# A change to a kernel

A Trainium2 kernel in raw Bass. Each change is traced through the code before it is run; then its result is given, and at the end why.

## The inputs

From the reference program:

~~~python
kernel_name = 'mk_vit_tower_d2_tok_img768_r4_2e4bf3'
~~~

The reference program's inputs, by name, type and shape:

~~~text
x: float32 [16, 3, 96, 96]
L0_tok_ln1_g: float32 [768]
L0_tok_ln1_b: float32 [768]
L0_tok_W_lin: float32 [768, 192]
L0_tok_b_lin: float32 [192]
L0_tok_ln2_g: float32 [192]
L0_tok_ln2_b: float32 [192]
L0_tok_pos_embedding: float32 [1, 37, 192]
L0_tok_cls_token: float32 [1, 1, 192]
L0_attn_W_in: float32 [192, 768]
L0_attn_W_x: float32 [384, 128]
L0_attn_W_dt: float32 [384, 384]
L0_attn_b_dt: float32 [384]
L0_attn_A_log: float32 [64]
L0_attn_D: float32 [384]
L0_attn_W_out: float32 [384, 192]
L0_ffn_gate_weight: float32 [8, 192]
L0_ffn_w1: float32 [8, 192, 768]
L0_ffn_b1: float32 [8, 768]
L0_ffn_w2: float32 [8, 768, 192]
L0_ffn_b2: float32 [8, 192]
L1_attn_w_qkv: float32 [192, 576]
L1_attn_w_out: float32 [192, 192]
L1_attn_b_out: float32 [192]
L1_attn_ln_g: float32 [192]
L1_attn_ln_b: float32 [192]
L1_ffn_Wg: float32 [192, 8]
L1_ffn_W1: float32 [8, 192, 384]
L1_ffn_b1: float32 [8, 384]
L1_ffn_W2: float32 [8, 384, 192]
L1_ffn_b2: float32 [8, 192]
~~~

## The kernel

This version passes the check below. Parts that the changes do not touch are left out, as marked.

~~~python
from contextlib import ExitStack
import concourse.bass as bass
from concourse import mybir
ALU = mybir.AluOpType
ACT = mybir.ActivationFunctionType
F32 = mybir.dt.float32
BF16 = mybir.dt.bfloat16
I32 = mybir.dt.int32
AX_X = mybir.AxisListType.X
B, CH, IMG, PATCH = 16, 3, 96, 16
G = IMG // PATCH
N = G * G
T = N + 1
TOK = B * T
D = 192
P = 96
K = D // P
PD = CH * PATCH * PATCH
DI = 2 * D
KI = DI // P
NS = 64
E = 8
NH, HD = 12, 16
HG = 4
NG = NH // HG
# ... lines 26 to 32 stand in the diff
ROW_BLIN, ROW_LN2G, ROW_LN2B, ROW_BDT, ROW_D = 0, 2, 4, 6, 10
ROW_BOUT, ROW_LNG, ROW_LNB, ROW_GW, ROW_CLS, ROW_POS = 14, 16, 18, 20, 36, 38
NROWS = ROW_POS + 2 * T
H0, H1 = 768, 384
ROW_B0, ROW_B1 = 0, E * H0 // 128
NROWS_B = ROW_B1 + E * H1 // 128
# ... lines 39 to 41 left out
def layer_norm_pe(pe, s, x, sq, over, mean_ps, var_ps, pieces):
    for p, (a, b) in enumerate(pieces):
        for k in range(K):
            mm = pe.matmul(mean_ps[p][0:P, 0:b - a], over, x[:, k, a:b], start=(k == 0), stop=(k == K - 1))
        mm.then_inc(s["mean"], 1)
    for p, (a, b) in enumerate(pieces):
        pe.wait_ge(s["squared"], s["base"] + p + 1)
        for k in range(K):
            mm = pe.matmul(var_ps[p][0:P, 0:b - a], over, sq[:, k, a:b], start=(k == 0), stop=(k == K - 1))
        mm.then_inc(s["var"], 1)
# ... lines 52 to 58 left out
def layer_norm_dve(dve, s, x, xc, std, out, mean_ps, pieces):
    for p, (a, b) in enumerate(pieces):
        dve.wait_ge(s["mean"], s["base"] + p + 1)
        dve.tensor_tensor(xc[:, :, a:b], x[:, :, a:b],
                          mean_ps[p][0:P, 0:b - a].unsqueeze(1).to_broadcast([P, K, b - a]),
                          ALU.subtract).then_inc(s["centred"], 1)
    for p, (a, b) in enumerate(pieces):
        dve.wait_ge(s["std"], s["base"] + p + 1)
        dve.reciprocal(std[:, a:b], std[:, a:b]).then_inc(s["rstd"], 1)
        dve.wait_ge(s["rstd"], s["base"] + p + 1)
# ... lines 69 to 75 stand in the diff
        def sb_in(ctx, tag=""):
            return lambda name, shape, dt=F32: ctx.enter_context(nc.sbuf_tensor(tag + name, shape, dt))
        sb = sb_in(whole)
        PS = whole.enter_context(nc.psum_tensor("PS", [128, 8 * BANK], F32))
        def bank(i, n=1):
            return PS[:, i * BANK:(i + n) * BANK]
        h = sb("h", [P, K, TOK])
        ident = sb("ident", [128, 128])
        over = sb("over", [P, P])
        ones = sb("ones", [128, 128])
        eps = sb("eps", [128, 1])
        V = sb("V", [P, NROWS])
        VB = sb("VB", [128, NROWS_B])
        xn = sb("xn", [P, K, TPAD])
        xc = sb("xc", [P, K, TOK])
        sq = sb("sq", [P, K, TOK])
# ... lines 92 to 112 stand in the diff
    NP = B * N
    pieces = ((0, NP // 2), (NP // 2, NP))
    with ExitStack() as ctx:
        sb = sb_in(ctx)
        img = sb("img", [B * G, CH, PATCH, G, PATCH])
        normed = sb("normed", [B * G, G, CH * PATCH, PATCH])
        rows = sb("rows", [NROWS, P])
# ... lines 120 to 123 left out
        stats = sb("stats", [B * G, G, 2, 6])
        mv = sb("mv", [B * G, G, 2])
        rstd1 = sb("rstd1", [B * G, G])
# ... lines 127 to 151 left out
        with nc.Block() as block:
            @block.sync
            def _(sp):
                for c in range(CH):
                    for b in range(B):
                        sp.dma_start(img[b * G:(b + 1) * G, c, :, :, :].rearrange("g p n w -> g (p n w)"),
                                     x_v[b, :, c, :]).then_inc(s_img, 16)
            @block.gpsimd
            def _(pool):
                pool.memset(ident[:, :], 0.0).then_inc(s_const, 1)
                pool.memset(ones[:, :], 1.0).then_inc(s_const, 1)
                pool.memset(over[:, :], 1.0 / D).then_inc(s_const, 1)
                pool.memset(eps[:, :], EPS).then_inc(s_const, 1)
                pool.wait_ge(s_const, 4)
                pool.affine_select(out=ident[:, :], in_=ident[:, :], compare_op=ALU.not_equal, fill=1.0,
                                   base=0, pattern=[[-1, 128]], channel_multiplier=1).then_inc(s_ident, 1)
            @block.scalar
            def _(act):
                for name, row, n in (("L0_tok_b_lin", ROW_BLIN, 2), ("L0_tok_ln2_g", ROW_LN2G, 2),
# ... lines 171 to 173 left out
                    act.dma_start(rows[row:row + n, :], A[name].rearrange("(r p) -> r p", p=P)).then_inc(s_rows, 16)
                act.dma_start(rows[ROW_GW:ROW_GW + 2 * E, :],
                              A["L0_ffn_gate_weight"].rearrange("e (r p) -> (e r) p", p=P)).then_inc(s_rows, 16)
                act.dma_start(rows[ROW_CLS:ROW_CLS + 2, :],
                              A["L0_tok_cls_token"].rearrange("a b (r p) -> (a b r) p", p=P)).then_inc(s_rows, 16)
                act.dma_start(rows[ROW_POS:NROWS, :],
                              A["L0_tok_pos_embedding"].rearrange("a t (r p) -> (a t r) p", p=P)).then_inc(s_rows, 16)
                act.dma_start(rows_b[ROW_B0:ROW_B1, :],
                              A["L0_ffn_b1"].rearrange("e (r p) -> (e r) p", p=128)).then_inc(s_rows, 16)
# ... lines 183 to 213 left out
            def _(pe):
                pe.wait_ge(s_ident, 1)
                pe.wait_ge(s_rows, 13 * 16)
                pe.transpose(bank(7)[0:P, 0:NROWS], rows[:, :], ident[0:NROWS, 0:NROWS]).then_inc(s_vecT, 1)
                pe.transpose(bank(6)[:, 0:NROWS_B], rows_b[:, :], ident[0:NROWS_B, 0:NROWS_B]).then_inc(s_vecT, 1)
# ... lines 219 to 236 left out
                for m in range(K):
                    for p, (a, b) in enumerate(pieces):
                        for j in range(2 * CH):
                            mm = pe.matmul(bank(4 + 2 * m + p)[0:P, 0:b - a], wl[:, j // 2, j % 2, m * P:(m + 1) * P],
                                           xT[:, j, a:b], start=(j == 0), stop=(j == 2 * CH - 1))
                        mm.then_inc(s_lin, 1)
# ... lines 243 to 245 left out
            def _(dve):
                dve.wait_ge(s_img, 16 * CH * B)
# ... lines 248 to 257 left out
                for n in range(G):
                    dve.tensor_scalar(normed[:, n, :, :], flat[:, :, n, :], mv[:, n, 0:1], rstd1[:, n:n + 1],
                                      ALU.subtract, ALU.mult).then_inc(s_norm, 1)
                dve.wait_ge(s_vecT, 3)
                dve.tensor_copy(V[:, :], bank(7)[0:P, 0:NROWS]).then_inc(s_vec, 1)
# ... lines 263 to 266 left out
                pos = V[:, ROW_POS:NROWS].rearrange("p (t k) -> p k t", k=K)
                dve.tensor_tensor(cp[:, :], V[:, ROW_CLS:ROW_CLS + K], pos[:, :, 0], ALU.add).then_inc(s_cls, 1)
                dve.wait_ge(s_cls, 1)
                for k in range(K):
                    hv = h[:, k, :].rearrange("p (b t) -> p b t", t=T)
                    dve.tensor_copy(hv[:, :, 0:1], cp[:, k:k + 1].unsqueeze(1).to_broadcast([P, B, 1]))
                    dve.wait_ge(s_aff, k + 1)
                    dve.tensor_tensor(hv[:, :, 1:T], y0[:, k, :].rearrange("p (b t) -> p b t", t=N),
                                      pos[:, k, 1:T].unsqueeze(1).to_broadcast([P, B, N]), ALU.add)
def build_scan_block(nc, A, sem, sb_in, bank, g):
    h, ident, over, ones, eps, V = (g[n] for n in ("h", "ident", "over", "ones", "eps", "V"))
    xn, xc, sq, std = (g[n] for n in ("xn", "xc", "sq", "std"))
    GRP = P // 4
    COLS = GRP * T
    STEPS = DI // 2 // GRP
    ROWS = 2 * 3 * KI
    bc_d = nc.dram_tensor("bc_rows", [B, ROWS, P, T], BF16).ap()
    with ExitStack() as ctx:
        sb = sb_in(ctx)
# ... lines 286 to 295 stand in the diff
            sb2 = sb_in(ctx2)
            w_in = sb2("w_in", [P, K, 2 * DI])
            w_b = sb2("w_b", [P, KI, 2, NS])
            w_c = sb2("w_c", [P, KI, 2, NS])
            w_dt = sb2("w_dt", [P, KI, DI])
            xp = sb2("xp", [P, KI, TOK])
# ... lines 302 to 312 left out
            s_a = sem("a_ready")
            s_cz = sem("c_zeroed")
            s_pj = sem("proj_done")
            s_evd = sem("proj_copied_dve")
            s_eva = sem("proj_copied_act")
# ... lines 318 to 331 left out
            with nc.Block() as block:
                @block.sync
                def _(sp):
                    sp.dma_start(w_in[:, :, :], A["L0_attn_W_in"].rearrange("(k p) d -> p k d", p=P)).then_inc(s_w, 16)
                    sp.dma_start(w_dt[:, :, :], A["L0_attn_W_dt"].rearrange("(k p) d -> p k d", p=P)).then_inc(s_w, 16)
                    wx = A["L0_attn_W_x"].rearrange("(k p) d -> p k d", p=P)
                    for u in range(2):
                        sp.dma_start(w_b[:, :, u, :], wx[:, :, 0:NS]).then_inc(s_w, 16)
                        sp.dma_start(w_c[:, :, u, :], wx[:, :, NS:2 * NS]).then_inc(s_w, 16)
                        sp.dma_start(a_neg[u * NS:(u + 1) * NS, :],
                                     A["L0_attn_A_log"].rearrange("(n a) -> n a", a=1)).then_inc(s_al, 16)
# ... lines 343 to 349 stand in the diff
                    for part in range(3):
                        for half in range(2):
                            sv = sel[:, :, :, half * NS:(half + 1) * NS]
                            pool.affine_select(out=sv, in_=sv, compare_op=ALU.not_equal, fill=1.0,
                                               base=-(part * KI + 2 * half), pattern=[[-3 * KI, 2], [-1, 2], [0, NS]],
                                               channel_multiplier=1).then_inc(s_sel, 1)
                            n += 1
                            pool.wait_ge(s_sel, n)
                    for m in range(KI):
                        pool.wait_ge(s_lo, m + 1)
                        pool.tensor_tensor(dt[:, m, :], e[:, m, :], dt[:, m, :], ALU.subtract).then_inc(s_cor, 1)
                    for m in range(KI):
                        pool.wait_ge(s_hi, KI + m + 1)
                        pool.tensor_tensor(res[1][:, m, :], dtx[:, m, :], parts[:, 1, 0, m, :], ALU.subtract).then_inc(s_r1, 1)
                    for m in range(KI):
                        pool.wait_ge(s_mid, KI + m + 1)
                        pool.tensor_tensor(parts[:, 1, 2, m, :], res[1][:, m, :], parts[:, 1, 1, m, :], ALU.subtract)
                @block.tensor
                def _(pe):
# ... lines 369 to 371 left out
                    def project(grp, lhs, rhs, kk, width):
                        if grp >= 4:
                            if grp - 4 <= 8:
                                pe.wait_ge(s_evd, grp - 3)
                            else:
                                pe.wait_ge(s_eva, grp - 12)
                        o = bank(2 * (grp % 4), 2)
                        for a, b in WIDE:
                            for k in range(kk):
                                mm = pe.matmul(o[0:width, a:b], lhs[:, k, :], rhs[:, k, a:b], start=(k == 0), stop=(k == kk - 1))
                        mm.then_inc(s_pj, 1)
# ... lines 383 to 385 left out
                    for m in range(KI):
                        project(KI + m, w_dt[:, :, m * P:(m + 1) * P], xp, KI, P)
                    project(8, w_b[:, :, :, :].rearrange("p k u n -> p k (u n)"), xp, KI, 128)
                    project(9, w_c[:, :, :, :].rearrange("p k u n -> p k (u n)"), xp, KI, 128)
                    for m in range(KI):
                        project(10 + m, w_in[:, :, DI + m * P:DI + (m + 1) * P], xn, K, P)
                @block.scalar
                def _(act):
# ... lines 394 to 397 left out
                    act.mul(a_neg[:, :], a_neg[:, :], -1.0).then_inc(s_a, 1)
                    for m in range(KI):
                        act.wait_ge(s_evd, KI + m + 1)
                        act.activation(e[:, m, :], v[:, m, :], ACT.Abs).then_inc(s_abs, 1)
                        act.wait_ge(s_abs, m + 1)
                        act.activation(e[:, m, :], e[:, m, :], ACT.Exp, scale=-1.0).then_inc(s_exp, 1)
                        act.wait_ge(s_exp, m + 1)
# ... lines 405 to 416 stand in the diff
                            act.copy(parts[:, w, 0, m, :], (dt, dtx)[w][:, m, :]).then_inc(s_hi, 1)
                    for w in range(2):
                        for m in range(KI):
                            act.wait_ge(s_low if w == 0 else s_r1, m + 1)
                            act.copy(parts[:, w, 1, m, :], res[w][:, m, :]).then_inc(s_mid, 1)
                    for m in range(KI):
                        act.wait_ge(s_pj, 11 + m)
                        act.activation(silu[:, m, :], bank(2 * ((10 + m) % 4), 2)[0:P, 0:TOK], ACT.Silu).then_inc(s_eva, 1)
                @block.vector
                def _(dve):
                    layer_norm_dve(dve, L, h, xc, std, xn, [bank(0), bank(1)], HALVES)
                    for m in range(KI):
                        dve.wait_ge(s_pj, m + 1)
                        dve.tensor_copy(xp[:, m, :], bank(2 * m, 2)[0:P, 0:TOK]).then_inc(s_evd, 1)
                    for m in range(KI):
                        dve.wait_ge(s_pj, KI + m + 1)
                        dve.tensor_scalar(v[:, m, :], bank(2 * m, 2)[0:P, 0:TOK], V[:, ROW_BDT + m:ROW_BDT + m + 1], None,
                                          ALU.add).then_inc(s_evd, 1)
                    dve.wait_ge(s_pj, 9)
# ... lines 436 to 442 stand in the diff
                    for m in range(KI):
                        dve.wait_ge(s_cor, m + 1)
                        dve.wait_ge(s_ln, m + 1)
                        dve.tensor_tensor(l[:, m, :], l[:, m, :], dt[:, m, :], ALU.add).then_inc(s_sum, 1)
                        dve.wait_ge(s_sum, m + 1)
                        dve.scalar_tensor_tensor(dt[:, m, :], v[:, m, :], 0.0, l[:, m, :], ALU.max, ALU.add).then_inc(s_dt, 1)
                    for m in range(KI):
                        dve.wait_ge(s_dt, m + 1)
                        dve.tensor_tensor(dtx[:, m, :], dt[:, m, :], xp[:, m, :], ALU.mult).then_inc(s_dtx, 1)
# ... lines 452 to 454 left out
                    for m in range(KI):
                        dve.wait_ge(s_hi, m + 1)
                        dve.tensor_tensor(res[0][:, m, :], dt[:, m, :], parts[:, 0, 0, m, :], ALU.subtract).then_inc(s_low, 1)
                    for m in range(KI):
                        dve.wait_ge(s_mid, m + 1)
# ... lines 460 to 471 stand in the diff
        s_bb = sem("b_copied")
        s_pdt = sem("dt_spread")
# ... lines 474 to 485 stand in the diff
                def store(b, slot):
                    sp.dma_start(bc_d[bass.ds(b, 1)].rearrange("a r p t -> p (a r) t"),
                                 parts[:, :, :, :, bass.ds(b * T, T)].rearrange("p w i k t -> p (w i k) t")
                                 ).then_inc(s_wr[slot], 16)
                def load(b, slot):
                    sp.dma_start(rows[:, slot, :], bc_d[bass.ds(b, 1)].rearrange("a r p t -> (a r) (p t)")
                                 ).then_inc(s_rd[slot], 16)
                store(0, 0)
                store(1, 1)
                for b in range(2):
                    sp.wait_ge(s_wr[b], 16)
                    load(b, b)
# ... lines 498 to 609 stand in the diff
        s_po = sem("scan_out_done")
        with nc.Block() as block:
            @block.vector
            def _(dve):
                for m in range(KI):
                    dve.tensor_tensor(yT[:, m, :], yT[:, m, :], silu[:, m, :], ALU.mult).then_inc(s_gy, 1)
                for m in range(K):
                    dve.wait_ge(s_po, m + 1)
                    dve.tensor_tensor(h[:, m, :], h[:, m, :], bank(2 * m, 2)[0:P, 0:TOK], ALU.add)
            @block.tensor
            def _(pe):
                pe.wait_ge(s_wout, 16)
                pe.wait_ge(s_gy, KI)
                for m in range(K):
                    for a, b in WIDE:
                        for k in range(KI):
                            mm = pe.matmul(bank(2 * m, 2)[0:P, a:b], w_out[:, k, m * P:(m + 1) * P], yT[:, k, a:b],
                                           start=(k == 0), stop=(k == KI - 1))
                    mm.then_inc(s_po, 1)
def build_attention(nc, A, sem, sb_in, bank, g):
    h, ident, over, ones, eps, V = (g[n] for n in ("h", "ident", "over", "ones", "eps", "V"))
    xn, xc, sq, std = (g[n] for n in ("xn", "xc", "sq", "std"))
    STEPS = B // 2
    QPAD = TOK + 64 - T
    with ExitStack() as ctx:
        sb = sb_in(ctx)
# ... lines 636 to 662 left out
        s_y = sem("att_out_done")
# ... lines 664 to 667 left out
        with nc.Block() as block:
            @block.sync
            def _(sp):
                sp.wait_ge(s_z, 2)
                wqkv = A["L1_attn_w_qkv"].rearrange("(k p) (w h d) -> p w k h d", p=P, w=3, h=NH)
                for w in range(2):
                    for k in range(K):
                        sp.dma_start(wq[:, w, k, :, 0:HD], wqkv[:, w, k, :, :]).then_inc(s_w, 16)
                sp.dma_start(wv[:, :, :], A["L1_attn_w_qkv"].rearrange("(k p) d -> p k d", p=P)[:, :, 2 * D:3 * D]).then_inc(s_w, 16)
                wo_v = A["L1_attn_w_out"].rearrange("(g j i) d -> j i g d", g=NG, j=HG)
                for j in range(HG):
                    sp.dma_start(wo[32 * j:32 * j + HD, :, :], wo_v[j]).then_inc(s_w, 16)
            @block.gpsimd
            def _(pool):
                pool.memset(wq[:, :, :, :, :], 0.0).then_inc(s_z, 1)
                pool.memset(wo[:, :, :], 0.0).then_inc(s_z, 1)
                pool.memset(qk[:, :, :, TOK:QPAD], 0.0).then_inc(s_z, 1)
                pool.memset(v[:, :, :, HD:32], 0.0).then_inc(s_z, 1)
            @block.tensor
            def _(pe):
# ... lines 688 to 691 left out
                for w in range(2):
                    for c in range(NG):
# ... lines 694 to 696 left out
                        for a, b in WIDE:
                            for k in range(K):
                                mm = pe.matmul(bank(2 * (n % 4), 2)[:, a:b],
# ... lines 700 to 703 left out
                for b in range(B):
                    if b >= 4:
                        pe.wait_ge(s_ve, b - 3)
                    for k in range(K):
                        mm = pe.matmul(bank(4 + b % 4)[0:T, 0:D], xn[:, k, b * T:(b + 1) * T], wv[:, k, :],
                                       start=(k == 0), stop=(k == K - 1))
                    mm.then_inc(s_v, 1)
                def scores(r):
                    if r >= 1:
                        pe.wait_ge(s_sub, r)
                    for c in range(NG):
                        for u in range(2):
                            t0 = (2 * r + u) * T
                            for j in range(HG):
                                mm = pe.matmul(bank(j)[64 * u:64 * u + 64, c * T:(c + 1) * T],
# ... lines 719 to 729 left out
                def values(r):
# ... lines 731 to 733 left out
                    for c in range(NG):
                        for j in range(HG):
                            for u in range(2):
                                mm = pe.matmul(bank(7)[32 * j:32 * j + 32, (2 * c + u) * T:(2 * c + u + 1) * T],
# ... lines 738 to 748 left out
                for m in range(K):
                    for p, (a, b) in enumerate(HALVES):
                        for c in range(NG):
                            mm = pe.matmul(bank(4 + 2 * m + p)[0:P, 0:b - a], wo[:, c, m * P:(m + 1) * P], oT[:, c, a:b],
# ... lines 753 to 757 left out
            def _(act):
# ... lines 759 to 783 left out
            def _(dve):
# ... lines 785 to 810 left out
def build_moe(nc, A, sem, sb_in, bank, g, layer, out=None):
    h, ident, over, ones, eps, V, VB = (g[n] for n in ("h", "ident", "over", "ones", "eps", "V", "VB"))
# ... lines 813 to 815 left out
    MC = H // 128
# ... lines 817 to 823 left out
    with ExitStack() as ctx:
        sb = sb_in(ctx, f"{tag}_")
# ... lines 826 to 871 left out
            need = sb("need", [128, 1])
# ... lines 873 to 883 left out
        with nc.Block() as block:
# ... lines 885 to 915 left out
            def _(pool):
                pool.memset(xn[:, :, TOK:TPAD], 0.0).then_inc(s_pad, 1)
                pool.memset(valid[:, 0:1], 1.0).then_inc(s_pad, 1)
                pool.memset(valid[:, 1:2], 0.0).then_inc(s_pad, 1)
                for s in range(2):
                    pool.memset(hid[s][:, :, TOK:TPAD], 0.0).then_inc(s_pad, 1)
                pool.wait_ge(s_pad, 5)
                for c, fill in ((0, 0.0), (1, -1.0)):
                    pool.affine_select(out=valid[:, c:c + 1], in_=valid[:, c:c + 1], compare_op=ALU.is_ge, fill=fill,
                                       base=LAST - 1, pattern=[[0, 1]], channel_multiplier=-1).then_inc(s_pad, 1)
                if layer == 0:
                    pool.memset(T_[:, :], 0).then_inc(s_pad, 1)
                    pool.memset(cand[:, :], 1 << BITS[0]).then_inc(s_pad, 1)
                    pool.memset(scT[:, :], 0.0).then_inc(s_pad, 1)
                    pool.memset(ones_r[:, :], 1.0).then_inc(s_pad, 1)
                    pool.memset(gT[:, :], 0.0).then_inc(s_pad, 1)
                    pool.affine_select(out=tri[:, :], in_=ones[0:E, 0:E], compare_op=ALU.is_ge, fill=0.0,
                                       base=-1, pattern=[[1, E]], channel_multiplier=-1).then_inc(s_pad, 1)
                else:
                    for e in range(E):
                        pool.memset(em[:, :, e:e + 1], float(e - E)).then_inc(s_pad, 1)
            n_pad = 13 if layer == 0 else 7 + E
            @block.tensor
            def _(pe):
# ... lines 940 to 945 left out
                for i in range(TT5):
                    for k in range(K):
                        mm = pe.matmul(bank(7)[:, i * E:(i + 1) * E], xn[:, k, i * 128:(i + 1) * 128], wg[:, k, :],
# ... lines 949 to 953 left out
                def product1(e, s, turn, opening=False, between=None):
                    pe.wait_ge(s_w1[s], 16 * (turn + 1))
                    for m in range(MC):
                        if not (opening and e == 0 and m < 2):
                            pe.wait_ge(s_hid, MC * e + m - 1)
                        for a, b in WIDE:
                            for k in range(K):
                                mm = pe.matmul(bank(2 * ((s * MC + m) % 2), 2)[:, a:b], w1[s][:, k, m * 128:(m + 1) * 128],
# ... lines 962 to 966 left out
                def product2(e, s, turn, opening=False):
                    pe.wait_ge(s_w2[s], 16 * (turn + 1))
                    pe.wait_ge(s_hid, MC * (e + 1))
                    for j in range(NB2):
                        if not opening:
                            pe.wait_ge(s_acc, NB2 * e - NB2 + j + 1)
                        for i in range(2 * j, min(2 * j + 2, TT5)):
                            for m in range(MC):
                                mm = pe.matmul(bank(4 + j)[:, (i % 2) * D:(i % 2 + 1) * D],
# ... lines 976 to 1015 left out
                if layer == 0:
                    for m in range(K):
                        for i in range(TT5):
# ... lines 1019 to 1021 left out
                            mm = pe.matmul(o, acc[:, i, m * P:(m + 1) * P], ident[:, 0:n], start=False, stop=True)
                        mm.then_inc(s_fin, 1)
                else:
                    for i in range(TT5):
# ... lines 1026 to 1028 left out
                        for k in range(K):
                            mm = pe.matmul(bank(i)[0:n, k * P:(k + 1) * P], h[:, k, i * 128:i * 128 + n],
# ... lines 1031 to 1033 left out
            def _(act):
                layer_norm_act(act, L, xc, sq, std, eps[0:P, :], [bank(2), bank(3)], HALVES)
                act.wait_ge(s_ei, 1)
                if layer == 0:
                    act.activation(ex[:, :, :], sc[:, :, :], ACT.Exp).then_inc(s_ex, 1)
                else:
                    act.activation(pr[1][:, :], m1[:, :], ACT.Exp).then_inc(s_ex, 1)
                act.wait_ge(s_pad, n_pad)
                def expert(e, s, opening=False):
                    for m in range(MC):
                        act.wait_ge(s_m1, MC * e + m + 1)
                        if m == 0 and not opening:
                            act.wait_ge(s_m2, NB2 * (e - 1))
                        act.activation(hid[s][:, m, 0:TOK], bank(2 * ((s * MC + m) % 2), 2)[:, 0:TOK], gelu,
                                       bias=VB[:, bass.ds(row_b1 + MC * e + m, 1)]).then_inc(s_hid, 1)
                expert(0, 0, opening=True)
                expert(1, 1, opening=True)
                with act.Fori(1, E // 2) as i:
                    for s in range(2):
                        expert(2 * i + s, s)
            @block.vector
            def _(dve):
# ... lines 1056 to 1066 left out
                if layer == 0:
# ... lines 1068 to 1096 left out
                    dve.tensor_tensor(gT[:, 0:TOK], pre[:, :], scT[:, 0:TOK], ALU.mult).then_inc(s_g, 1)
                    dve.wait_ge(s_gp, 1)
                    link(dve.tensor_copy(gate[:, :, :].rearrange("p i e -> p (i e)"), bank(7)[:, 128:128 + TT5 * E]))
                else:
# ... lines 1101 to 1116 left out
                    dve.tensor_tensor(gate[:, :, :], oh[0][:, :, :], oh[1][:, :, :], ALU.add).then_inc(s_gd, 1)
# ... lines 1118 to 1137 left out
                if layer == 0:
                    for m in range(K):
                        dve.wait_ge(s_fin, m + 1)
                        dve.tensor_tensor(h[:, m, :], h[:, m, :], bank(2 * m, 2)[0:P, 0:TOK], ALU.add)
                else:
                    for i in range(TT5):
                        n = 128 if i < TT5 - 1 else LAST
                        dve.wait_ge(s_fin, TT5)
                        dve.tensor_tensor(fin[0:n, i, :], acc[0:n, i, :], bank(i)[0:n, 0:D], ALU.add).then_inc(s_fin, 1)
# ... lines 1147 to 1152 left out
def kernel(**inputs):
# ... lines 1154 to 1156 left out
    nc = _bacc.Bacc("TRN2", target_bir_lowering=False, num_devices=1)
    arrays, aps = {}, {}
    for name in _INS:
        a = _np.ascontiguousarray(inputs[name])
        arrays[f"in_{name}"] = a
# ... lines 1162 to 1167 stand in the diff
~~~

## The check

Each version is built for the chip and then run in the instruction-level simulator with its race detector on. The run must end, and the outputs must be finite and agree with the reference within bounds. A version can fail by a data race, a semaphore race, a deadlock, NaN or inf, wrong values, a read of memory that it has not written, or a refusal by the build. The simulator fills memory that was never written with NaN and refuses most reads of bytes that still belong to an earlier tile.

## Change 1, to the kernel above

~~~diff
--- before.py
+++ after.py
@@ -26,7 +26,6 @@
 EPS = 1e-5
 BANK = 512
 TT5 = 5
-STOP = 5
 TPAD = TT5 * 128
 HALVES = ((0, TOK // 2), (TOK // 2, TOK))
 WIDE = ((0, BANK), (BANK, TOK))
@@ -69,7 +68,7 @@
         dve.tensor_tensor(out[:, :, a:b], xc[:, :, a:b],
                           std[:, a:b].unsqueeze(1).to_broadcast([P, K, b - a]),
                           ALU.mult).then_inc(s["out"], 1)
-def build_tower(nc, A, out, stop=99):
+def build_tower(nc, A, out):
     with ExitStack() as whole:
         def sem(name):
             return whole.enter_context(nc.semaphore(name))
@@ -92,21 +91,10 @@
         std = sb("std", [P, TOK])
         norm = layer_norm_sems(sem)
         build_tokens(nc, A, sem, sb_in, bank, locals())
-        if stop >= 2:
-            build_scan_block(nc, A, sem, sb_in, bank, locals())
-        if stop >= 3:
-            build_moe(nc, A, sem, sb_in, bank, locals(), layer=0)
-        if stop >= 4:
-            build_attention(nc, A, sem, sb_in, bank, locals())
-        if stop >= 5:
-            build_moe(nc, A, sem, sb_in, bank, locals(), layer=1, out=out)
-        else:
-            with nc.Block() as block:
-                s_dump = sem("dump")
-                @block.sync
-                def _(sp):
-                    sp.dma_start(out.rearrange('b t (k p) -> p k (b t)', p=P, k=K)[:, 0, :].unsqueeze(1) if False else out.rearrange('b t d -> (b t d)').rearrange('(p f) -> p f', p=P), h[:, :, :].rearrange('p k t -> p (k t)')).then_inc(s_dump, 16)
-                    sp.wait_ge(s_dump, 16)
+        build_scan_block(nc, A, sem, sb_in, bank, locals())
+        build_moe(nc, A, sem, sb_in, bank, locals(), layer=0)
+        build_attention(nc, A, sem, sb_in, bank, locals())
+        build_moe(nc, A, sem, sb_in, bank, locals(), layer=1, out=out)
 def build_tokens(nc, A, sem, sb_in, bank, g):
     h, ident, over, ones, eps, V, VB = (g[n] for n in ("h", "ident", "over", "ones", "eps", "V", "VB"))
     xc, sq, std = (g[n] for n in ("xc", "sq", "std"))
@@ -286,10 +274,11 @@
         sel = sb("sel", [ROWS, 2, 2, 128], BF16)
         a_neg = sb("a_neg", [128, 1])
         Bs = sb("Bs", [128, TOK])
-        Cs = sb("Cs", [128, TOK, 2])
+        Cs = sb("Cs", [128, TOK])
+        c_diag = sb("c_diag", [128, 2, T * (2 * T + 1) + T])
         parts = sb("parts", [P, 2, 3, KI, TOK], BF16)
         silu = sb("silu", [P, KI, TOK])
-        xpD = sb("xpD", [P, KI, TOK])
+        yT = sb("yT", [P, KI, TOK])
         w_out = sb("w_out", [P, KI, D])
         s_wout = sem("wout_loaded")
         with ExitStack() as ctx2:
@@ -343,7 +332,7 @@
                     sp.dma_start(w_out[:, :, :], A["L0_attn_W_out"].rearrange("(k p) d -> p k d", p=P)).then_inc(s_wout, 16)
                 @block.gpsimd
                 def _(pool):
-                    pool.memset(Cs[:, :, :], 0.0).then_inc(s_cz, 1)
+                    pool.memset(c_diag[:, :, :], 0.0).then_inc(s_cz, 1)
                     pool.memset(sel[:, :, :, :], 0.0).then_inc(s_selz, 1)
                     pool.wait_ge(s_selz, 1)
                     n = 0
@@ -405,12 +394,7 @@
                         act.activation(l[:, m, :], e[:, m, :], ACT.Ln, bias=1.0).then_inc(s_ln, 1)
                     act.wait_ge(s_cz, 1)
                     act.wait_ge(s_pj, 10)
-                    for u in range(2):
-                        c = act.copy(Cs[u * NS:(u + 1) * NS, :, u], bank(2, 2)[u * NS:(u + 1) * NS, 0:TOK])
-                        if u == 1:
-                            c.then_inc(s_eva, 1)
-                        else:
-                            c.then_inc(s_a, 1)
+                    act.copy(Cs[:, :], bank(2, 2)[:, 0:TOK]).then_inc(s_eva, 1)
                     for w in range(2):
                         for m in range(KI):
                             act.wait_ge(s_z0 if w == 0 else s_dtx, m + 1)
@@ -436,7 +420,7 @@
                     dve.tensor_copy(Bs[:, :], bank(0, 2)[:, 0:TOK]).then_inc(s_evd, 1)
                     dve.wait_ge(s_evd, KI)
                     for m in range(KI):
-                        dve.tensor_scalar(xpD[:, m, :], xp[:, m, :], V[:, ROW_D + m:ROW_D + m + 1], None, ALU.mult)
+                        dve.tensor_scalar(yT[:, m, :], xp[:, m, :], V[:, ROW_D + m:ROW_D + m + 1], None, ALU.mult)
                     for m in range(KI):
                         dve.wait_ge(s_exp, m + 1)
                         dve.tensor_scalar(dt[:, m, :], e[:, m, :], 1.0, -1.0, ALU.add, ALU.add).then_inc(s_lo, 1)
@@ -460,12 +444,11 @@
                         dve.tensor_tensor(parts[:, 0, 2, m, :], res[0][:, m, :], parts[:, 0, 1, m, :], ALU.subtract)
         sb3 = sb_in(ctx)
         rows = sb3("rows_bc", [ROWS, 2, P * T], BF16)
-        xs = sb3("xs", [128, 2, COLS])
+        xs = sb3("xs", [128, 4, COLS])
         u_ = sb3("u", [128, 4, COLS])
         hs = sb3("hs", [128, 2, 2, P, T])
-        cb = sb3("cb", [128, 2, T, 2])
+        y_tok = sb3("y_tok", [2 * T, 2, DI // 2])
         bb = sb3("bb", [128, 2, T])
-        yT = sb3("yT", [P, KI, TOK])
         s_wr = [sem("rows_stored_0"), sem("rows_stored_1")]
         s_rd = [sem("rows_loaded_0"), sem("rows_loaded_1")]
         s_cb = sem("c_copied")
@@ -474,12 +457,32 @@
         s_px = sem("dtx_spread")
         s_da = sem("decay_ready")
         s_xs = sem("dtx_copied")
-        s_u = sem("u_ready")
+        s_u = sem("u_from_pool")
+        s_ud = sem("u_from_dve")
         s_sc = sem("scanned")
         s_y = sem("y_summed")
+        s_yc = sem("y_copied")
+        s_yt = sem("y_transposed")
+        PST = STEPS - 1
+        LEAD = 2
+        share = [T * s // STEPS for s in range(STEPS + 1)]
+        Y_STEP = 1
         def decay_ps(c):
             return bank(2 * (c % 2), 2)[:, 0:COLS]
-        share = [0] + [2 * T * s // (STEPS - 1) for s in range(STEPS)]
+        x_ps = bank(4, 2)[:, 0:COLS]
+        def wait_count(eng, s, count):
+            if not (isinstance(count, int) and count <= 0):
+                eng.wait_ge(s, count)
+        def ahead(b, c):
+            return (0, c + LEAD) if c + LEAD < STEPS else (1, c + LEAD - STEPS)
+        def images(eng, image):
+            for b in range(2):
+                image(b, 0, b)
+            with eng.Fori(1, B // 2 - 1) as i:
+                for slot in range(2):
+                    image(2 * i + slot, i, slot)
+            for slot in range(2):
+                image(B - 2 + slot, B // 2 - 1, slot, last=(slot == 1))
         with nc.Block() as block:
             @block.sync
             def _(sp):
@@ -498,112 +501,153 @@
                     store(b + 2, b)
                 with sp.Fori(1, B // 2 - 1) as i:
                     for slot in range(2):
-                        sp.wait_ge(s_px, STEPS * (2 * i + slot - 1))
+                        sp.wait_ge(s_pdt, STEPS * (2 * i + slot - 1))
                         sp.wait_ge(s_wr[slot], 16 * (i + 1))
                         load(2 * i + slot, slot)
                         store(2 * i + slot + 2, slot)
                 for b in range(B - 2, B):
                     sp.wait_ge(s_wr[b % 2], 16 * (b // 2 + 1))
-                    sp.wait_ge(s_px, STEPS * (b - 1))
+                    sp.wait_ge(s_pdt, STEPS * (b - 1))
                     load(b, b % 2)
             @block.tensor
             def _(pe):
+                def spread(out, w, c, slot, done):
+                    at = (c % (STEPS // 2)) * COLS
+                    for x0, x1 in ((0, BANK), (BANK, COLS)):
+                        mm = pe.matmul(out[:, x0:x1], sel[:, w, c // (STEPS // 2), :],
+                                       rows[:, slot, at + x0:at + x1], start=True, stop=True)
+                    mm.then_inc(done, 1)
+                def spread_x(b, turn, c, slot):
+                    if c == 0:
+                        pe.wait_ge(s_rd[slot], 16 * (turn + 1))
+                        wait_count(pe, s_ud, b)
+                    else:
+                        wait_count(pe, s_xs, PST * b + c)
+                    spread(x_ps, 1, c, slot, s_px)
                 def sums(slot, first, last):
-                    for n in range(first, last):
-                        t, c = n // 2, n % 2
-                        mm = pe.matmul(bank(6 + slot)[0:P, 4 * t + 2 * c:4 * t + 2 * c + 2],
-                                       hs[:, slot, c, :, t], cb[:, slot, t, :], start=True, stop=True)
-                    if last == 2 * T:
+                    for t in range(first, last):
+                        mm = pe.matmul(bank(6 + slot)[0:2 * T, 0:DI // 2],
+                                       c_diag[:, slot, 2 * T * t:2 * T * (t + 1)], hs[:, slot, :, :, t].rearrange("p c f -> p (c f)"),
+                                       start=(t == 0), stop=(t == T - 1))
+                    if last == T:
                         mm.then_inc(s_y, 1)
-                def image(b, turn, slot, opening=False):
-                    pe.wait_ge(s_rd[slot], 16 * (turn + 1))
+                def turn_y(b, slot):
+                    pe.wait_ge(s_yc, b + 1)
+                    for c in range(2):
+                        mm = pe.transpose(bank(6 + slot)[0:P, 256 + c * 2 * T:256 + (c + 1) * 2 * T],
+                                          y_tok[:, slot, c * P:(c + 1) * P], ident[0:2 * T, 0:2 * T])
+                    mm.then_inc(s_yt, 1)
+                def image(b, turn, slot, last=False):
+                    first = isinstance(b, int) and b == 0
                     for c in range(STEPS):
-                        at = (c % (STEPS // 2)) * COLS
-                        for w in range(2):
-                            if w == 0 and not (opening and c < 2):
-                                pe.wait_ge(s_sc, STEPS * b + c - 1)
-                            if w == 1 and not (opening and c < 1):
-                                pe.wait_ge(s_xs, STEPS * b + c)
-                            o = decay_ps(c) if w == 0 else bank(4, 2)[:, 0:COLS]
-                            for x0, x1 in ((0, BANK), (BANK, COLS)):
-                                mm = pe.matmul(o[:, x0:x1], sel[:, w, c // (STEPS // 2), :],
-                                               rows[:, slot, at + x0:at + x1], start=True, stop=True)
-                            mm.then_inc(s_px if w else s_pdt, 1)
-                        if c >= 1 and not opening:
-                            if c == 1:
+                        wait_count(pe, s_sc, STEPS * b + c - 1)
+                        spread(decay_ps(c), 0, c, slot, s_pdt)
+                        d, cx = ahead(b, c)
+                        if not (last and d):
+                            spread_x(b + d, turn + (d if slot else 0), cx, slot ^ d)
+                        if c == Y_STEP and not (isinstance(b, int) and b < 2):
+                            turn_y(b - 2, slot)
+                        if not first:
+                            if c == 0:
                                 pe.wait_ge(s_sc, STEPS * b)
-                                pe.wait_ge(s_cb, b)
+                                pe.wait_ge(s_cb, 2 * b)
                             sums(1 - slot, share[c], share[c + 1])
-                image(0, 0, 0, opening=True)
-                image(1, 0, 1)
-                with pe.Fori(1, B // 2) as i:
-                    for slot in range(2):
-                        image(2 * i + slot, i, slot)
+                for c in range(LEAD):
+                    spread_x(0, 0, c, 0)
+                images(pe, image)
                 pe.wait_ge(s_sc, STEPS * B)
-                pe.wait_ge(s_cb, B)
-                sums((B - 1) % 2, 0, 2 * T)
+                pe.wait_ge(s_cb, 2 * B)
+                turn_y(B - 2, 0)
+                sums((B - 1) % 2, 0, T)
+                turn_y(B - 1, 1)
             @block.scalar
             def _(act):
-                def image(b, slot, opening=False):
-                    if not opening:
-                        act.wait_ge(s_y, b - 1)
+                def copy_b(b, slot):
+                    wait_count(act, s_u, PST * (b - 1))
+                    wait_count(act, s_ud, b - 1)
                     act.copy(bb[:, slot, :], Bs[:, bass.ds(b * T, T)]).then_inc(s_bb, 1)
-                    act.copy(cb[:, slot, :, :], Cs[:, bass.ds(b * T, T), :]).then_inc(s_cb, 1)
+                def copy_c(b, slot):
+                    wait_count(act, s_y, b - 1)
+                    for u in range(2):
+                        diag = c_diag[u * NS:(u + 1) * NS, slot, u * T:u * T + T * (2 * T + 1)]
+                        act.copy(diag.rearrange("p (t x) -> p t x", x=2 * T + 1)[:, :, 0],
+                                 Cs[u * NS:(u + 1) * NS, bass.ds(b * T, T)]).then_inc(s_cb, 1)
+                def copy_y(b, slot):
+                    act.wait_ge(s_y, b + 1)
+                    act.copy(y_tok[:, slot, :], bank(6 + slot)[0:2 * T, 0:DI // 2]).then_inc(s_yc, 1)
+                def copy_x(b, c):
+                    if c >= PST:
+                        return
+                    act.wait_ge(s_px, STEPS * b + c + 1)
+                    if c >= 4:
+                        wait_count(act, s_u, PST * b + c - 3)
+                    else:
+                        wait_count(act, s_u, PST * (b - 1) + (c + 5 if c < 3 else c + 1))
+                    act.copy(xs[:, c % 4, :], x_ps).then_inc(s_xs, 1)
+                def image(b, turn, slot, last=False):
                     for c in range(STEPS):
                         act.wait_ge(s_pdt, STEPS * b + c + 1)
                         d = decay_ps(c).rearrange("p (f t) -> p f t", t=T)[:, :, 1:T]
                         act.activation(d, d, ACT.Exp, scale=a_neg[:, 0:1]).then_inc(s_da, 1)
-                        act.wait_ge(s_px, STEPS * b + c + 1)
-                        if not (opening and c < 2):
-                            act.wait_ge(s_u, STEPS * b + c - 1)
-                        act.copy(xs[:, c % 2, :], bank(4, 2)[:, 0:COLS]).then_inc(s_xs, 1)
-                image(0, 0, opening=True)
-                image(1, 1)
-                with act.Fori(1, B // 2) as i:
-                    for slot in range(2):
-                        image(2 * i + slot, slot)
+                        if c == 0 and not (isinstance(b, int) and b < 2):
+                            copy_y(b - 2, slot)
+                        if c == 4:
+                            copy_c(b, slot)
+                            if not last:
+                                copy_b(b + 1, 1 - slot)
+                        dx, cx = ahead(b, c)
+                        if not (last and dx):
+                            copy_x(b + dx, cx)
+                copy_b(0, 0)
+                for c in range(LEAD):
+                    copy_x(0, c)
+                images(act, image)
+                copy_y(B - 2, 0)
+                copy_y(B - 1, 1)
             @block.gpsimd
             def _(pool):
-                def image(b, slot, opening=False):
+                def image(b, turn, slot, last=False):
                     pool.wait_ge(s_bb, b + 1)
-                    for c in range(STEPS):
-                        pool.wait_ge(s_xs, STEPS * b + c + 1)
-                        if not (opening and c < 4):
-                            pool.wait_ge(s_sc, STEPS * b + c - 3)
+                    for c in range(PST):
+                        pool.wait_ge(s_xs, PST * b + c + 1)
+                        wait_count(pool, s_sc, STEPS * b + c - 3)
                         pool.tensor_tensor(u_[:, c % 4, :].rearrange("p (f t) -> p f t", t=T),
-                                           xs[:, c % 2, :].rearrange("p (f t) -> p f t", t=T),
+                                           xs[:, c % 4, :].rearrange("p (f t) -> p f t", t=T),
                                            bb[:, slot, :].unsqueeze(1).to_broadcast([128, GRP, T]),
                                            ALU.mult).then_inc(s_u, 1)
-                image(0, 0, opening=True)
-                image(1, 1)
-                with pool.Fori(1, B // 2) as i:
-                    for slot in range(2):
-                        image(2 * i + slot, slot)
+                images(pool, image)
             @block.vector
             def _(dve):
                 def take_y(b, slot):
-                    dve.wait_ge(s_y, b + 1)
+                    dve.wait_ge(s_yt, b + 1)
                     o = yT[:, :, bass.ds(b * T, T)].rearrange("p (u c) t -> p u c t", u=2)
-                    x = xpD[:, :, bass.ds(b * T, T)].rearrange("p (u c) t -> p u c t", u=2)
-                    dve.tensor_tensor(o, bank(6 + slot)[0:P, 0:4 * T].rearrange("p (t c u) -> p u c t", c=2, u=2),
-                                      x, ALU.add)
-                def image(b, slot, older=True):
+                    dve.tensor_tensor(o, bank(6 + slot)[0:P, 256:256 + 4 * T].rearrange("p (c u t) -> p u c t", c=2, u=2),
+                                      o, ALU.add)
+                def image(b, turn, slot, last=False):
+                    older = not (isinstance(b, int) and b < 2)
                     for c in range(STEPS):
-                        if c == 0 and older:
-                            dve.wait_ge(s_y, b - 1)
+                        if c == 0:
+                            wait_count(dve, s_y, b - 1)
                         dve.wait_ge(s_da, STEPS * b + c + 1)
-                        dve.wait_ge(s_u, STEPS * b + c + 1)
+                        if c < PST:
+                            dve.wait_ge(s_u, PST * b + c + 1)
+                        else:
+                            dve.wait_ge(s_ud, b + 1)
                         f = (c % (STEPS // 2)) * GRP
                         dve.tensor_tensor_scan(
                             hs[:, slot, c // (STEPS // 2), f:f + GRP, :].rearrange("p f t -> p (f t)"),
                             decay_ps(c), u_[:, c % 4, :], 0.0, ALU.mult, ALU.add).then_inc(s_sc, 1)
-                        if c == 1 and older:
+                        if c == Y_STEP + 2 and older:
                             take_y(b - 2, slot)
-                image(0, 0, older=False)
-                image(1, 1, older=False)
-                with dve.Fori(1, B // 2) as i:
-                    for slot in range(2):
-                        image(2 * i + slot, slot)
+                        if c == PST - 2:
+                            dve.wait_ge(s_px, STEPS * (b + 1))
+                            dve.wait_ge(s_bb, b + 1)
+                            dve.wait_ge(s_sc, STEPS * b + PST - 3)
+                            dve.tensor_tensor(u_[:, PST % 4, :].rearrange("p (f t) -> p f t", t=T),
+                                              x_ps.rearrange("p (f t) -> p f t", t=T),
+                                              bb[:, slot, :].unsqueeze(1).to_broadcast([128, GRP, T]),
+                                              ALU.mult).then_inc(s_ud, 1)
+                images(dve, image)
                 take_y(B - 2, 0)
                 take_y(B - 1, 1)
         s_gy = sem("y_gated")
@@ -1162,6 +1206,6 @@
         aps[name] = nc.dram_tensor(f"in_{name}", a.shape, mybir.dt.from_np(a.dtype), kind="ExternalInput").ap()
     shape = (B, T, D)
     out = nc.dram_tensor("out_tokens", shape, F32, kind="ExternalOutput").ap()
-    build_tower(nc, aps, out, STOP)
+    build_tower(nc, aps, out)
     r = _run(nc, [arrays], core_ids=[0])
     return r.results[0]["out_tokens"]
~~~

### Trace

1. Hunks in order.
 - `STOP` and the staged `build_tower` go; all five builders run.
 - `Cs` becomes [128, 592]; `c_diag` [128, 2, 2812] is new; `yT` replaces `xpD` in the outer scope.
 - Pool zeroes `c_diag`; Act copies `Cs` in one piece; DVE puts xp·D into `yT`.
 - `xs` gets 4 slots, `y_tok` is new, `cb` goes.
 - Semaphores `s_ud`, `s_yc`, `s_yt` are new; `s_u` is Pool's only.
 - SP's reload wait moves from `s_px` to `s_pdt`.
 - PE, Act, Pool and DVE loops are rewritten: x spread two steps ahead, y summed by a diagonal C, transposed, then added into `yT`.

2. Numbers: B=16, T=37, GRP=24, COLS=888, STEPS=8, PST=7. `images` runs b=0,1, then i=1..6 (b=2..13), then 14 and 15. The old path already ran all five builders with STOP=5, so the first hunk changes nothing executed.

3. Space in the scan block, bytes per partition. Globals: 4736+512+384+512+4+448+288+5120+4736+4736+2368 = 23844. Outer scope: 1024+4+2368+2368+22496+28416+9472+9472+3072 = 78692. Third scope: rows 14208, xs 14208, u 14208, hs 56832, y_tok 1536, bb 296 = 101288. Total 203824; the Trainium skill gives about 208 KiB = 212992 usable. It fits by about 9 KB. The projection block grows by 20128; its hidden tensors prevent an exact total.

4. Does the diagonal hit the right columns? `diag` starts at `u*T` with step 75; block t starts at 74t, so entry t lands at column 37u+t, at most 73. The slice for u=1 ends at 37+2775 = 2812, the exact width. The rest stays zero from the Pool memset in the earlier block. Each matmul is [128,74]ᵀ × [128,192]; accumulating over t leaves row (u,t) equal to the C·h sum of half u. `hs[..., t]` merges (c f) at stride 37. Correct.

5. Does the transpose keep layout? `y_tok` chunk c [74, 96] goes to columns 256+74c, so the bank reads (c u t), which is `take_y`'s pattern; `yT` is split (u c), matching k = 2u+c in `sel`. Columns end at 404, inside the bank. `yT` was filled in the earlier block, so the in-place add has its D term.

6. Could the transpose's start clear a running group in its bank? `turn_y(b-2, slot)` runs in image b while `sums(1 - slot)` accumulates b-1 in the other bank. Group b-2 closed at `share[8]` = 37 in image b-1. The second transpose clears bits, not data. No damage.

7. x_ps reuse. Step c≥1 waits `s_xs >= 7b+c`, so step c-1 is copied. Step 0 waits `s_ud >= b`, meaning DVE read step 7 of b-1. In image 0 the lead spreads wait 0 (skipped) and 1. For b=5, step 7 waits 42, every Act copy of image 5. Closed.

8. xs slots. c=4..6 wait `s_u >= 7b+c-3`, the multiply of step c-4. For c=0..2 the previous occupant is c+4 of b-1: 7(b-1)+c+5. For c=3 it is step 3: 7(b-1)+4. All match; in image 0 the counts are at most 0 and skipped.

9. u_ slots. Pool step c waits `s_sc >= 8b+c-3`: same image for c≥4, step c+4 of the previous image for c<4, including step 7 in slot 3. DVE's own write to slot 3 waits 8b+4, scan 3 done, and scan 7 waits `s_ud >= b+1`, which also covers the same-engine read-after-write. Closed.

10. Is `s_pdt` enough for SP to overwrite `rows`? Load b waits 8(b-1): decay step 7 of b-2. The x spreads of b-2 end at its c=5, earlier on PE, and the skill says matmuls complete in program order. Conversely PE reads the new rows at c=6 of b-1, after `s_rd[slot]`. Turns: b=1 hands turn 1, slot 0 to b=2; b=13 hands i+1 = 7; b=14 hands 7, slot 1. Correct.

11. Other buffers. `copy_c` waits `s_y >= b-1`, sums of b-2 finished, before rewriting that `c_diag` slot; sums of b-1 wait `s_cb >= 2b`, both halves. DVE waits the same `s_y` before `hs`. `copy_b(b+1)` waits `s_u >= 7b` and `s_ud >= b`, so both readers of that `bb` slot from image b-1 are done. `copy_y(b)` overwrites `y_tok` after `s_y >= b+1`, later on PE than `turn_y(b-2)`.

12. Bank 6/7 conflicts. Act reads the bank of b-2 and PE transposes only after `s_yc`; DVE reads after `s_yt`. PE writes that bank again at c=0 of b+1, after `s_sc >= 8(b+1)`; scan 7 of b follows `take_y(b-2)` on DVE, whose queue is strict FIFO. The banks do not meet.

13. Deadlock around c=5..7? PE c=5 needs scan 3 and Act's copy of step 6, made at Act c=4 after `copy_c` and `copy_b`, whose counts belong to earlier images. DVE then finishes scan 5, sees `s_px = 8(b+1)`, multiplies and raises `s_ud`; PE c=6 continues to x step 0 of b+1. Act `copy_x(b+1, 0)` waits `s_u >= 7b+5`: Pool step 4, needing only scan 0. Moves forward.

14. Deadlock around c=0..3? Act `copy_y(b-2)` waits `s_y >= b-1`, raised at c=7 of PE image b-1. PE x step 3 needs Act's copy of step 2, behind that `copy_y`; then `turn_y` follows, and DVE asks for it only before scan 4. No cycle.

15. Tail. b=15 skips ahead steps and `copy_b(16)`. Act's `copy_y(14)` meets `s_y` 15 from PE image 15; `turn_y(14)`, final sums, `copy_y(15)` at 16, `turn_y(15)`, then both `take_y`. Counts meet exactly.

16. Operands and removed lines. Pool touches no PSUM; DVE's step-7 multiply and `take_y` have one PSUM input each. The removed second `s_a` increment has no printed waiter; the left-out Act lines precede it. `s_eva` still rises once for group 9, so `project(13)` is satisfied.

17. Forecast: no fault found. The riskiest new access is DVE's write of `u_[:, 3]` between Pool's writes, closed by `s_sc >= 8b+4` before it and Pool's `s_sc` wait after it. The residual risk is builder limits and hidden lines.

Verdict before the run: it passes the check (chance of passing: 86 in 100).

### Result

The version passed the check.

## Why change 1 passed

A near version was refused by the build:

~~~text
AssertionError: ran out of SBUF while allocating tensor yT (dt.float32[96, 4, 592]); need 9472B, have 8952B (base=220392, top=229344)
  line 1224, in kernel: build_tower(nc, aps, out, STOP)
  line 96, in build_tower: build_scan_block(nc, A, sem, sb_in, bank, locals())
  line 464, in build_scan_block: yT = sb3("yT", [P, KI, TOK])
  line 77, in <lambda>: return lambda name, shape, dt=F32: ctx.enter_context(nc.sbuf_tensor(tag + name, shape, dt))
~~~

From that version to this one (the hunks that bear on the fault; 7 others are left out):

~~~diff
--- before.py
+++ after.py
@@ -291,5 +279,5 @@
         parts = sb("parts", [P, 2, 3, KI, TOK], BF16)
         silu = sb("silu", [P, KI, TOK])
-        xpD = sb("xpD", [P, KI, TOK])
+        yT = sb("yT", [P, KI, TOK])
         w_out = sb("w_out", [P, KI, D])
         s_wout = sem("wout_loaded")
@@ -433,5 +421,5 @@
                     dve.wait_ge(s_evd, KI)
                     for m in range(KI):
-                        dve.tensor_scalar(xpD[:, m, :], xp[:, m, :], V[:, ROW_D + m:ROW_D + m + 1], None, ALU.mult)
+                        dve.tensor_scalar(yT[:, m, :], xp[:, m, :], V[:, ROW_D + m:ROW_D + m + 1], None, ALU.mult)
                     for m in range(KI):
                         dve.wait_ge(s_exp, m + 1)
@@ -462,5 +450,4 @@
         y_tok = sb3("y_tok", [2 * T, 2, DI // 2])
         bb = sb3("bb", [128, 2, T])
-        yT = sb3("yT", [P, KI, TOK])
         s_wr = [sem("rows_stored_0"), sem("rows_stored_1")]
         s_rd = [sem("rows_loaded_0"), sem("rows_loaded_1")]
@@ -636,7 +622,6 @@
                     dve.wait_ge(s_yt, b + 1)
                     o = yT[:, :, bass.ds(b * T, T)].rearrange("p (u c) t -> p u c t", u=2)
-                    x = xpD[:, :, bass.ds(b * T, T)].rearrange("p (u c) t -> p u c t", u=2)
                     dve.tensor_tensor(o, bank(6 + slot)[0:P, 256:256 + 4 * T].rearrange("p (c u t) -> p u c t", c=2, u=2),
-                                      x, ALU.add)
+                                      o, ALU.add)
                 def image(b, turn, slot, last=False):
                     older = not (isinstance(b, int) and b < 2)
~~~

The refusal concerns SBUF in the scan block, where `c_diag` alone adds 22,496 bytes per partition. The near version kept both `xpD` and a separate `yT`, each 4 × 592 × 4 = 9,472 bytes. Its message says `yT` needs 9,472 bytes and 8,952 remain (229,344 − 220,392), so it overran by 520.

This version allocates one buffer, `yT = sb("yT", [P, KI, TOK])`, where `xpD` stood, fills it by `dve.tensor_scalar(yT[:, m, :], xp[:, m, :], ...)` and drops the later `sb3` allocation. The scan block then ends at about base 220,392, 8,952 below the limit. The deciding rule is the message's allocator limit; the Trainium skill's 224 KiB per partition agrees with its top to within 32 bytes (229,376 against 229,344), and the base appears to count the 16 KiB scratch.

Sharing is sound because `take_y` reads and writes the same view `o`. Each image's columns are added to once, after `s_yt >= b + 1`, and xp·D was written in the earlier block.

The near version's 7 other hunks are not printed. The refusal came at an allocation during the build, so its schedule was not run. The new pipeline's counts close as the trace found.

On a chip. No chip run of this version is shown, and a pass in the simulator leaves that open.

The trace in hindsight. The forecast was right. Step 3 decided the space question: its 203,824 bytes and 16,384 of scratch give 220,208, against 220,392 in the message, 184 less, which leaves the fit unchanged. Steps 7 to 15 close the new waits.

Step 8 is partly false: "in image 0 the counts are at most 0 and skipped" holds for c = 0..3 only; c = 4..6 wait for 1, 2 and 3, the multiplies of steps 0 to 2. The finding stands. Step 13's "needing only scan 0" leaves out Pool's wait `s_xs >= 7b+5`, Act's copy of step 4; that copy comes earlier on Act, so there is still no cycle.

Step 3 left the projection block's total open and step 16 rested on left-out Act lines for `s_a`; the pass settles both for the build and simulator.

To carry over. When a change adds a large SBUF buffer, sum the scope that stays live with it and check whether a result buffer can share the bytes of its own addend, as `yT` does here, with the addend written first and each column read once.
